# A change to a kernel

A Trainium2 kernel in Tile for eight cores. Each change is traced through the code before it is run; then its result is given, and at the end why.

## The inputs

From the reference program:

~~~python
kernel_name = 'mk_conv_seq_d1_conv_nchw512_2362bf'
_drawn_inputs = setup_float32
def setup_float32(seed: int = 0):
    np.random.seed(seed)
    _w = jnp.asarray
    def _rec_inputs():
        import jax
        import jax.numpy as jnp
        _gk = jax.random.key(0)
        x = 7.22e-05 + 1 * jax.random.normal(jax.random.fold_in(_gk, 1), (16, 512, 32, 32), jnp.float32)
        return x
    x = _rec_inputs()
    def _L0_conv_setup():
        import jax, jax.numpy as jnp
        import numpy as np
        N_HEADS = 8
        N_GROUPS = 32
        EPS = 1e-05
        key = jax.random.key(0)
        ks = jax.random.split(key, 3)
        B, C, H, W = (16, 512, 32, 32)
        x = jax.random.normal(ks[0], (B, C, H, W), dtype=jnp.float32)
        gn_w = jnp.ones((C,), dtype=jnp.float32)
        gn_b = jnp.zeros((C,), dtype=jnp.float32)
        qkv_w = jax.random.normal(ks[1], (3 * C, C), dtype=jnp.float32) * (1.0 / np.sqrt(C))
        qkv_b = jnp.zeros((3 * C,), dtype=jnp.float32)
        proj_w = jax.random.normal(ks[2], (C, C), dtype=jnp.float32) * (1.0 / np.sqrt(C))
        proj_b = jnp.zeros((C,), dtype=jnp.float32)
        return {'x': x, 'gn_w': gn_w, 'gn_b': gn_b, 'qkv_w': qkv_w, 'qkv_b': qkv_b, 'proj_w': proj_w, 'proj_b': proj_b}
    _L0_conv_all = _L0_conv_setup()
    _L0_conv_in = {k: v for k, v in _L0_conv_all.items() if k in ('gn_w', 'gn_b', 'qkv_w', 'qkv_b', 'proj_w', 'proj_b', )}
    del _L0_conv_all
    return {
        "x": x,
        "L0_conv_gn_w": _L0_conv_in["gn_w"],
        "L0_conv_gn_b": _L0_conv_in["gn_b"],
        "L0_conv_qkv_w": _L0_conv_in["qkv_w"],
        "L0_conv_qkv_b": _L0_conv_in["qkv_b"],
        "L0_conv_proj_w": _L0_conv_in["proj_w"],
        "L0_conv_proj_b": _L0_conv_in["proj_b"],
    }
def setup_float32(seed=0):
    import zlib
    import numpy as np
    out = dict(_drawn_inputs(seed))
    spreads = {'L0_conv_gn_w': (1.0, 0.6),
     'L0_conv_gn_b': (0.0, 0.1),
     'L0_conv_qkv_b': (0.0, 0.1),
     'L0_conv_proj_b': (0.0, 0.1)}
    factors = {}
    for name, (base, spread) in spreads.items():
        noise = np.random.default_rng([zlib.crc32(name.encode()), seed]).standard_normal(out[name].shape)
        drawn = base * np.exp(spread * noise) if base else spread * noise
        out[name] = jnp.asarray(drawn.astype(out[name].dtype))
    for name, factor in factors.items():
        out[name] = (out[name] * factor).astype(out[name].dtype)
    return out
def setup_inputs():
    return {k: jnp.asarray(v).astype(jnp.bfloat16) for k, v in setup_float32(0).items()}
~~~

## The kernel

This version passes the check below.

~~~python
from concourse import bass, mybir
from concourse.libnrt import PhysicalAddress, logical_to_physical_core_id, get_dma_mask_from_physical
BF = mybir.dt.bfloat16
F32 = mybir.dt.float32
ALU = mybir.AluOpType
ACTF = mybir.ActivationFunctionType
ENG = mybir.EngineType
def input_shard_spec():
    return {"x": (("core_a", "core_b", "hbm"), None, None, None)}
EPS = 1e-5
NB = 2
NQ = 4
TQ = 256
SCALE = 0.125
def kernel(tc, ins, outs):
    nc = tc.nc
    x, out = ins["x"], outs[0]
    xv = x.rearrange("b (k p) h w -> b p k (h w)", p=128)
    outv = out.rearrange("b (k p) h w -> b p k (h w)", p=128)
    outr = out.rearrange("(r b) c h w -> b r c (h w)", b=NB)
    wq_v = ins["L0_conv_qkv_w"].rearrange("(pr par th d) c -> th par d pr c", pr=4, par=2, th=3, d=64)
    wp_v = ins["L0_conv_proj_w"].rearrange("(ob p) c -> p ob c", p=128)
    bq_v = ins["L0_conv_qkv_b"].rearrange("(pr par th d) -> th pr par d", pr=4, par=2, th=3, d=64)
    with (
        tc.sbuf_pool(name="sb", bufs=1) as sb,
        tc.sbuf_pool(name="small", bufs=2) as small,
        tc.sbuf_pool(name="work", bufs=3) as work,
        tc.sbuf_pool(name="pa", bufs=5) as pa_pool,
        tc.sbuf_pool(name="pp", bufs=9) as pp,
        tc.psum_pool(name="ps_s", bufs=3) as ps_s,
        tc.psum_pool(name="ps_av", bufs=1) as ps_av,
        tc.psum_pool(name="ps_bg", bufs=1) as ps_bg,
        tc.tile_pool(name="dram", bufs=1, space=bass.MemoryType.DRAM) as dpool,
        nc.allow_non_contiguous_dma("small bias loads"),
        tc.manual_schedule(engines={ENG.PE, ENG.Activation}),
    ):
        xs = [[sb.tile([128, 1024], BF, name=f"x{b}{k}") for k in range(4)] for b in range(NB)]
        xn = [[sb.tile([128, 1024], BF, name=f"xn{b}{k}") for k in range(4)] for b in range(NB)]
        wraw = [sb.tile([128, 4, 512], BF, name=f"wraw{t}") for t in range(3)]
        wpraw = sb.tile([128, 4, 512], BF, name="wpraw")
        wT = [[sb.tile([128, 4, 128], BF, name=f"wT{t}{p}") for p in range(4)] for t in range(2)]
        wvT = sb.tile([128, 4, 512], BF, name="wvT")
        wpT = sb.tile([128, 4, 512], BF, name="wpT")
        qT = [[[sb.tile([128, 512], BF, name=f"q{b}{p}{h}") for h in range(2)] for p in range(4)] for b in range(NB)]
        kT = [[sb.tile([128, 1024], BF, name=f"k{b}{p}") for p in range(4)] for b in range(NB)]
        vv = [[sb.tile([128, 8, 65], BF, name=f"v{b}{s}") for s in range(8)] for b in range(NB)]
        ys = [[sb.tile([128, 4, TQ], BF, name=f"y{b}{t}") for t in range(NQ)] for b in range(NB)]
        ident = sb.tile([128, 128], BF, name="ident")
        gmat = sb.tile([128, 128], F32, name="gmat")
        gnrow = sb.tile([12, 128], BF, name="gnrow")
        qkvrow = sb.tile([12, 128], BF, name="qkvrow")
        bias = sb.tile([128, 24], F32, name="bias")
        bvb = sb.tile([128, 4], BF, name="bvb")
        pbias = sb.tile([128, 4], F32, name="pbias")
        mhalf = sb.tile([128, 4], F32, name="mhalf")
        scr = sb.tile([128, 1024], BF, name="scr")
        recv = [[dpool.tile([8, 512, TQ], BF, name=f"r{b}{t}") for t in range(NQ)] for b in range(NB)]
        for k in range(4):
            nc.sync.dma_start(out=xs[0][k][:], in_=xv[0][:, k, :])
        for i, nme in enumerate(("L0_conv_gn_w", "L0_conv_gn_b", "L0_conv_proj_b")):
            nc.gpsimd.dma_start(out=gnrow[4 * i:4 * i + 4, :], in_=ins[nme].rearrange("(k p) -> k p", p=128))
        for th in range(3):
            nc.gpsimd.dma_start(out=qkvrow[4 * th:4 * th + 4, :].rearrange("r (par d) -> r par d", par=2), in_=bq_v[th])
        for th in (1, 0, 2):
            for par in range(2):
                nc.sync.dma_start(out=wraw[th][64 * par:64 * par + 64], in_=wq_v[th, par])
        nc.sync.dma_start(out=wpraw[:], in_=wp_v)
        for k in range(4):
            nc.sync.dma_start(out=xs[1][k][:], in_=xv[1][:, k, :])
        nc.vector.memset(gmat[:], 1.0 / 16.0)
        nc.vector.memset(ident[:], 1.0)
        nc.vector.memset(mhalf[:], -0.5)
        nc.gpsimd.affine_select(out=ident[:], in_=ident[:], pattern=[[-1, 128]], compare_op=ALU.is_equal,
                                fill=0.0, base=0, channel_multiplier=1)
        g3 = gmat[:].rearrange("p (g j) -> p g j", j=16)
        nc.gpsimd.affine_select(out=g3, in_=g3, pattern=[[-16, 8], [0, 16]], compare_op=ALU.is_ge,
                                fill=0.0, base=0, channel_multiplier=1)
        nc.gpsimd.affine_select(out=g3, in_=g3, pattern=[[16, 8], [0, 16]], compare_op=ALU.is_ge,
                                fill=0.0, base=15, channel_multiplier=-1)
        nc.scalar.activation(mhalf[0:1, 0:1], mhalf[0:1, 0:1], ACTF.Exp, scale=0.0)
        nc.vector.memset(mhalf[0:1, 0:1], -0.5)
        def ones_cols(b):
            for s in range(8):
                nc.gpsimd.memset(vv[b][s][:, :, 64:65], 1.0)
        def copy(dst, src, b=None, act=False):
            if act:
                if b is None:
                    nc.scalar.copy(dst, src)
                else:
                    nc.scalar.activation(dst, src, ACTF.Identity, bias=b)
            elif b is None:
                nc.vector.tensor_copy(dst, src)
            else:
                nc.vector.tensor_scalar(dst, src, b, None, op0=ALU.add)
        def s_tile():
            return ps_s.tile([128, 1024], F32, name="S")
        def bg_tile():
            return ps_bg.tile([128, 512], F32, name="BG")
        def w_transpose(pt, src):
            for k in range(4):
                nc.tensor.transpose(pt[:, k], src[:, k * 128:(k + 1) * 128], ident[:])
        def w_unit(dst, src, act):
            pt = bg_tile()[:].bitcast(BF)[:, 0:512].rearrange("p (k o) -> p k o", k=4)
            w_transpose(pt, src)
            copy(dst, pt, act=act)
        def bn_block(b, k, mv):
            st = small.tile([128, 2, 6], F32, name="st")
            for h in range(2):
                nc.vector.bn_stats(st[:, h], xs[b][k][:, h * 512:(h + 1) * 512])
            nc.vector.bn_aggr(mv[:, k], st[:])
        def gn_finish(b, mv, nvar, engines):
            msq = small.tile([128, 4], F32, name="msq")
            if nvar:
                nc.vector.tensor_tensor(msq[:, 0:nvar], mv[:, 0:nvar, 0], mv[:, 0:nvar, 0], op=ALU.mult)
                nc.vector.tensor_tensor(mv[:, 0:nvar, 1], mv[:, 0:nvar, 1], msq[:, 0:nvar], op=ALU.add)
            gp = bg_tile()[:, 0:8]
            nc.tensor.matmul(gp, gmat[:], mv[:].rearrange("p n t -> p (n t)"), start=True, stop=True)
            gs = small.tile([128, 4, 2], F32, name="gs")
            nc.vector.tensor_copy(gs[:].rearrange("p n t -> p (n t)"), gp)
            a = small.tile([128, 4], F32, name="a")
            bb = small.tile([128, 4], F32, name="bb")
            nc.vector.tensor_tensor(msq[:], gs[:, :, 0], gs[:, :, 0], op=ALU.mult)
            nc.vector.tensor_tensor(a[:], gs[:, :, 1], msq[:], op=ALU.subtract)
            nc.vector.tensor_scalar(a[:], a[:], 0.0, EPS, op0=ALU.max, op1=ALU.add)
            nc.gpsimd.tensor_tensor(a[:], a[:], mhalf[:], op=ALU.pow)
            nc.vector.tensor_tensor(a[:], a[:], bias[:, 0:4], op=ALU.mult)
            nc.vector.tensor_tensor(bb[:], gs[:, :, 0], a[:], op=ALU.mult)
            nc.vector.tensor_tensor(bb[:], bias[:, 4:8], bb[:], op=ALU.subtract)
            for k in range(4):
                e = engines[k]
                if e == "act":
                    nc.scalar.activation(xn[b][k][:], xs[b][k][:], ACTF.Identity, scale=a[:, k:k + 1],
                                         bias=bb[:, k:k + 1])
                else:
                    e.tensor_scalar(xn[b][k][:], xs[b][k][:], a[:, k:k + 1], bb[:, k:k + 1],
                                    op0=ALU.mult, op1=ALU.add)
        def qk_mm(ps, b, th, p, h):
            for k in range(4):
                nc.tensor.matmul(ps, wT[th][p][:, k], xn[b][k][:, h * 512:(h + 1) * 512],
                                 start=(k == 0), stop=(k == 3))
        def qk_evac(ps, b, th, p, h, act=False):
            dst = kT[b][p][:, h * 512:(h + 1) * 512] if th else qT[b][p][h][:]
            copy(dst, ps, bias[:, 12 + 4 * th + p:13 + 4 * th + p], act)
        def v_mm(ps, b, s):
            for k in range(4):
                nc.tensor.matmul(ps, xn[b][k][:, s * 128:(s + 1) * 128], wvT[:, k, :],
                                 start=(k == 0), stop=(k == 3))
        def v_evac(ps, b, s, act=False):
            copy(vv[b][s][:, :, 0:64], ps.rearrange("p (h d) -> p h d", d=64), act=act)
        def mm(ps, u):
            (v_mm if u[0] == "v" else qk_mm)(ps, *u[1:])
        def ev(ps, u, act=False):
            (v_evac if u[0] == "v" else qk_evac)(ps, *u[1:], act=act)
        def unit(u, act=False):
            ps = bg_tile()[:]
            mm(ps, u)
            ev(ps, u, act)
        def double(u0, u1):
            ps = s_tile()
            mm(ps[:, 0:512], u0)
            mm(ps[:, 512:1024], u1)
            ev(ps[:, 0:512], u0, act=True)
            ev(ps[:, 512:1024], u1)
        def p_major(b, ts):
            return [(b, t, p, j) for p in range(4) for t in ts for j in range(4)]
        def t_major(b, ts):
            return [(b, t, p, j) for t in ts for p in range(4) for j in range(4)]
        slots = p_major(0, (0, 1)) + p_major(0, (2, 3)) + p_major(1, (0, 1)) + t_major(1, (2, 3))
        n = len(slots)
        P, av, A = {}, {}, {}
        def scores(i):
            b, t, p, j = slots[i]
            ps = s_tile()[:].rearrange("p (h s t) -> p h s t", h=2, s=2)
            for s2 in range(2):
                s = 2 * j + s2
                for h in range(2):
                    r = slice(64 * h, 64 * h + 64)
                    nc.tensor.matmul(ps[:, h, s2], kT[b][p][r, s * 128:(s + 1) * 128],
                                     qT[b][p][t // 2][r, (t % 2) * TQ:(t % 2 + 1) * TQ], start=True, stop=True)
            pt = pp.tile([128, 2, 2, TQ], BF, name="P")
            nc.scalar.activation(pt[:], ps, ACTF.Exp, scale=SCALE)
            P[i] = pt
        def attend(i):
            b, t, p, j = slots[i]
            if j == 0:
                av[0] = ps_av.tile([128, 2, 2, 65], F32, name="AV")
            acc, pt = av[0], P.pop(i)
            for s2 in range(2):
                s = 2 * j + s2
                for tt in range(2):
                    for h in range(2):
                        nc.tensor.matmul(acc[:, tt, h], pt[:, h, s2, tt * 128:(tt + 1) * 128],
                                         vv[b][s][:, 2 * p + h], start=(s == 0 and tt == 0 and h == 0),
                                         stop=(s == 7), skip_group_check=True)
            if j == 3:
                if p == 0:
                    A[b, t] = pa_pool.tile([128, 2, 512], BF, name="A")
                raw = work.tile([128, 2, 2, 65], F32, name="raw")
                nc.vector.tensor_copy(raw[:], acc[:])
                rz = small.tile([128, 4], F32, name="rz")
                rz4 = rz[:].rearrange("p (t h) -> p t h", t=2)
                nc.vector.reciprocal(rz4, raw[:, :, :, 64])
                nc.vector.tensor_tensor(
                    A[b, t][:, :, p * 128:(p + 1) * 128].rearrange("p t (h d) -> p t h d", h=2),
                    raw[:, :, :, 0:64], rz4.unsqueeze(3).to_broadcast([128, 2, 2, 64]), op=ALU.mult)
        hT = {}
        def out_transpose(b, t):
            pt = bg_tile()[:].bitcast(BF).rearrange("p (k t) -> p k t", k=4)
            for tt in range(2):
                for p in range(4):
                    nc.tensor.transpose(pt[:, p, tt * 128:(tt + 1) * 128],
                                        A[b, t][:, tt, p * 128:(p + 1) * 128], ident[:])
            h = work.tile([128, 4, TQ], BF, name="hT")
            nc.vector.tensor_copy(h[:], pt)
            hT[b, t] = h
        def out_proj(b, t, half):
            ps = bg_tile()[:].rearrange("p (o t) -> p o t", o=2)
            h = hT[b, t]
            for o2 in range(2):
                ob = 2 * half + o2
                for k in range(4):
                    nc.tensor.matmul(ps[:, o2], wpT[:, k, ob * 128:(ob + 1) * 128], h[:, k],
                                     start=(k == 0), stop=(k == 3))
            for o2 in range(2):
                ob = 2 * half + o2
                nc.vector.scalar_tensor_tensor(ys[b][t][:, ob], ps[:, o2], pbias[:, ob:ob + 1],
                                               xs[b][ob][:, t * TQ:(t + 1) * TQ], op0=ALU.add, op1=ALU.add)
        ones_cols(0)
        mv0 = sb.tile([128, 4, 2], F32, name="mv0")
        for k in range(3):
            bn_block(0, k, mv0)
        nc.scalar.activation(scr[:], xs[0][3][:], ACTF.Identity, scale=1.0 / 1024, accum_out=mv0[:, 3, 0:1])
        nc.scalar.activation(scr[:], xs[0][3][:], ACTF.Square, scale=1.0 / 32, accum_out=mv0[:, 3, 1:2])
        bp = ps_av.tile([128, 2, 2, 65], F32, name="AV")[:].rearrange("p a b c -> p (a b c)").bitcast(BF)
        nc.tensor.transpose(bp[:, 0:12], gnrow[:], ident[0:12, 0:12])
        nc.tensor.transpose(bp[:, 12:24], qkvrow[:], ident[0:12, 0:12])
        nc.scalar.copy(bias[:], bp[:, 0:24])
        nc.scalar.copy(bvb[:], bp[:, 20:24])
        pt = s_tile()[:].bitcast(BF)[:, 0:1024].rearrange("p (a k o) -> p a k o", a=2, k=4)
        for a, th in enumerate((1, 0)):
            w_transpose(pt[:, a], wraw[th][:, 0])
            nc.scalar.copy(wT[th][0][:], pt[:, a])
        gn_finish(0, mv0, 3, [nc.vector, nc.vector, "act", nc.gpsimd])
        for hp in range(2):
            pt = s_tile()[:].bitcast(BF)[:, 0:1024].rearrange("p (a k o) -> p k a o", a=2, k=4)
            for a in range(2):
                w_transpose(pt[:, :, a], wraw[2][:, 2 * hp + a])
            copy(wvT[:, :, hp * 256:(hp + 1) * 256].rearrange("p k (a o) -> p k a o", a=2), pt, act=True)
        double(("k", 0, 1, 0, 0), ("k", 0, 1, 0, 1))
        unit(("q", 0, 0, 0, 0))
        def wt(th, p):
            return lambda: w_unit(wT[th][p][:], wraw[th][:, p], True)
        def wpt(p):
            return lambda: w_unit(wpT[:, :, p * 128:(p + 1) * 128], wpraw[:, p], True)
        def pb_unit():
            pbp = bg_tile()
            for ob in range(4):
                for k in range(4):
                    nc.tensor.matmul(pbp[:, ob:ob + 1], wpT[:, k, ob * 128:(ob + 1) * 128], bvb[:, k:k + 1],
                                     start=(k == 0), stop=(k == 3))
            nc.vector.tensor_tensor(pbias[:], pbp[:, 0:4], bias[:, 8:12], op=ALU.add)
        V = lambda b, s: ("v", b, s)
        K = lambda b, p, h: ("k", b, 1, p, h)
        Q = lambda b, p, h: ("q", b, 0, p, h)
        early = [
            ((0, 1), [], (V(0, 0), V(0, 1)), [wt(1, 1), wt(0, 1)]),
            ((2, 3), [0], (V(0, 2), V(0, 3)), [lambda: unit(V(0, 4))]),
            ((4, 5), [1], (V(0, 5), V(0, 6)), [lambda: unit(V(0, 7)), wt(1, 2)]),
            ((6, 7), [2, 3, 4], (K(0, 1, 0), K(0, 1, 1)), [lambda: unit(Q(0, 1, 0)), wt(0, 2)]),
        ]
        for ss, atts, dbl, fns in early:
            for i in ss:
                scores(i)
            fns[0]()
            double(*dbl)
            for a in atts:
                attend(a)
            for f in fns[1:]:
                f()
        mv1 = sb.tile([128, 4, 2], F32, name="mv1")
        U = []
        def add(d, e, c, f):
            U.append((d, e, c, f))
        for p in (2, 3):
            if p == 3:
                add(8 * p - 4, 0, 0.25, wt(1, p))
                add(8 * p - 4, 0, 0.25, wt(0, p))
            for h in range(2):
                add(8 * p, 0, 1.05, lambda p=p, h=h: unit(K(0, p, h)))
            add(8 * p, 0, 1.05, lambda p=p: unit(Q(0, p, 0)))
        for p in range(4):
            add(26, 0, 0.25, wpt(p))
            add(32 + 8 * p, 0, 1.05, lambda p=p: unit(Q(0, p, 1)))
        add(30, 0, 0.3, pb_unit)
        for s in range(8):
            add(60 + s, 24, 1.05, lambda s=s: unit(V(1, s)))
        for p in range(4):
            for h in range(2):
                add(62 + 8 * p, 24, 1.05, lambda p=p, h=h: unit(K(1, p, h)))
            add(62 + 8 * p, 24, 1.05, lambda p=p: unit(Q(1, p, 0)))
            add(94 + 4 * p, 24, 1.05, lambda p=p: unit(Q(1, p, 1)))
        for (b, t), e, d in (((0, 0), 32, 60), ((0, 1), 36, 68), ((0, 2), 64, 90), ((0, 3), 68, 96),
                             ((1, 0), 96, 110), ((1, 1), 100, 114), ((1, 2), 116, 121)):
            add(d - 2, e, 0.55, lambda b=b, t=t: out_transpose(b, t))
            add(d - 1, e + 1, 1.05, lambda b=b, t=t: out_proj(b, t, 0))
            add(d, e + 2, 1.05, lambda b=b, t=t: out_proj(b, t, 1))
        U.sort(key=lambda u: u[0])
        i, att, credit = 8, 5, 0.0
        gn1 = False
        while i < n:
            burst = list(range(i, min(i + 3, n)))
            for s in burst:
                scores(s)
            i = burst[-1] + 1
            rate, acc = 0.0, 0.0
            for d, e, c, f in U:
                acc += c
                rate = max(rate, acc / max(d - burst[0], 3))
            credit = max(-1.5, min(credit, 1.5)) + rate * len(burst)
            todo = []
            for u in list(U):
                if (credit > 0.3 * u[2] and u[1] <= burst[0]) or u[0] < i + 3:
                    todo.append(u[3])
                    credit -= u[2]
                    U.remove(u)
            if not gn1 and i >= 12:
                gn1 = True
                for k in range(4):
                    bn_block(1, k, mv1)
                todo.insert(0, lambda: gn_finish(1, mv1, 4, [nc.gpsimd] * 4))
                ones_cols(1)
            atts = list(range(att, burst[0]))
            att = burst[0]
            seq = []
            nu, na = len(todo), len(atts)
            for idx, a in enumerate(atts):
                want = (nu * idx + na - 1) // max(na, 1)
                while nu - len(todo) < want and todo:
                    seq.append(todo.pop(0))
                seq.append(lambda a=a: attend(a))
                if slots[a][3] == 3 and todo:
                    seq.append(todo.pop(0))
            seq += todo
            for f in seq:
                f()
        for u in U:
            u[3]()
        for a in range(att, n):
            attend(a)
        b, t = NB - 1, NQ - 1
        hL = work.tile([128, 4, TQ], BF, name="hT")
        yp = [s_tile()[:].rearrange("p (o t) -> p o t", o=4) for _ in range(1)][0]
        def last_t(ps_):
            pt = bg_tile()[:].bitcast(BF).rearrange("p (k t) -> p k t", k=4)
            for tt in range(2):
                for p in ps_:
                    nc.tensor.transpose(pt[:, p, tt * 128:(tt + 1) * 128],
                                        A[b, t][:, tt, p * 128:(p + 1) * 128], ident[:])
            nc.vector.tensor_copy(hL[:, ps_[0]:ps_[-1] + 1], pt[:, ps_[0]:ps_[-1] + 1])
        last_t([0, 1, 2])
        for ob in range(4):
            nc.tensor.matmul(yp[:, ob], ident[:], xs[b][ob][:, t * TQ:(t + 1) * TQ], start=(ob % 2 == 0), stop=False,
                             skip_group_check=True)
            for k in range(3):
                nc.tensor.matmul(yp[:, ob], wpT[:, k, ob * 128:(ob + 1) * 128], hL[:, k], start=False, stop=False,
                                 skip_group_check=True)
        last_t([3])
        for ob in range(4):
            nc.tensor.matmul(yp[:, ob], wpT[:, 3, ob * 128:(ob + 1) * 128], hL[:, 3], start=False, stop=True,
                             skip_group_check=True)
        for ob in range(4):
            copy(ys[b][t][:, ob], yp[:, ob], pbias[:, ob:ob + 1], act=ob % 2 == 0)
        chunks = [(b, t) for b in range(NB) for t in range(NQ)]
        flat = [recv[b][t] for b, t in chunks]
        with tc.collective(replica_groups=[list(range(8))], shared_outs=[r[:] for r in flat], sems=len(chunks)) as cc:
            for arm in tc.SwitchCoreId([ENG.Pool]):
                rank = arm.logical % 8
                base = arm.logical - rank
                t_phys = logical_to_physical_core_id(base, arm.node_id_4)
                pa = PhysicalAddress.from_phys(t_phys, node_id=arm.node_id_4)
                if rank == 0:
                    cc.wait_entry_barrier(synchronizes=[r[:] for r in flat])
                    tot = sum(get_dma_mask_from_physical(
                        logical_to_physical_core_id(base + r, arm.node_id_4), t_phys).bit_count() for r in range(1, 8))
                    for i, (b, t) in enumerate(chunks):
                        nc.gpsimd.dma_start(outv[b, :, :, t * TQ:(t + 1) * TQ], ys[b][t][:])
                        cc.wait_inc(cc.sems[i], tot, acquire=[flat[i][:]])
                        nc.gpsimd.dma_start(outr[b, 1:8, :, t * TQ:(t + 1) * TQ], flat[i][1:8])
                else:
                    for i, (b, t) in enumerate(chunks):
                        cc.remote_dma(flat[i][rank].rearrange("(k p) t -> p k t", p=128), ys[b][t][:],
                                      remote_sem=cc.sems[i], pid=pa.pnc, routing_id=pa.rid,
                                      dma_engine_mask=get_dma_mask_from_physical(int(arm) % 128, t_phys))
~~~

## The check

Each version is built for the chip and then run in the instruction-level simulator with its race detector on. The run must end, and the outputs must be finite and agree with the reference within bounds. A version can fail by a data race, a semaphore race, a deadlock, NaN or inf, wrong values, a read of memory that it has not written, or a refusal by the build. The simulator fills memory that was never written with NaN and refuses most reads of bytes that still belong to an earlier tile. Tile gives a tile its slot at its first write; tiles of one tag take their slots in the order in which the code first writes them, while other ready work may be reordered; a deadlock over slots is found when the kernel is built.

## Change 1, to the kernel above

~~~diff
--- before.py
+++ after.py
@@ -32,7 +32,7 @@
         tc.psum_pool(name="ps_bg", bufs=1) as ps_bg,
         tc.tile_pool(name="dram", bufs=1, space=bass.MemoryType.DRAM) as dpool,
         nc.allow_non_contiguous_dma("small bias loads"),
-        tc.manual_schedule(engines={ENG.PE, ENG.Activation}),
+        tc.manual_schedule(engines={ENG.PE, ENG.Activation, ENG.DVE}),
     ):
         xs = [[sb.tile([128, 1024], BF, name=f"x{b}{k}") for k in range(4)] for b in range(NB)]
         xn = [[sb.tile([128, 1024], BF, name=f"xn{b}{k}") for k in range(4)] for b in range(NB)]
@@ -108,11 +108,10 @@
             for h in range(2):
                 nc.vector.bn_stats(st[:, h], xs[b][k][:, h * 512:(h + 1) * 512])
             nc.vector.bn_aggr(mv[:, k], st[:])
-        def gn_finish(b, mv, nvar, engines):
+            nc.vector.scalar_tensor_tensor(mv[:, k, 1:2], mv[:, k, 0:1], mv[:, k, 0:1], mv[:, k, 1:2],
+                                           op0=ALU.mult, op1=ALU.add)
+        def gn_finish(b, mv, engines):
             msq = small.tile([128, 4], F32, name="msq")
-            if nvar:
-                nc.vector.tensor_tensor(msq[:, 0:nvar], mv[:, 0:nvar, 0], mv[:, 0:nvar, 0], op=ALU.mult)
-                nc.vector.tensor_tensor(mv[:, 0:nvar, 1], mv[:, 0:nvar, 1], msq[:, 0:nvar], op=ALU.add)
             gp = bg_tile()[:, 0:8]
             nc.tensor.matmul(gp, gmat[:], mv[:].rearrange("p n t -> p (n t)"), start=True, stop=True)
             gs = small.tile([128, 4, 2], F32, name="gs")
@@ -155,11 +154,11 @@
             ps = bg_tile()[:]
             mm(ps, u)
             ev(ps, u, act)
-        def double(u0, u1):
+        def double(u0, u1, act=True):
             ps = s_tile()
             mm(ps[:, 0:512], u0)
+            ev(ps[:, 0:512], u0, act=act)
             mm(ps[:, 512:1024], u1)
-            ev(ps[:, 0:512], u0, act=True)
             ev(ps[:, 512:1024], u1)
         def p_major(b, ts):
             return [(b, t, p, j) for p in range(4) for t in ts for j in range(4)]
@@ -225,22 +224,26 @@
                 ob = 2 * half + o2
                 nc.vector.scalar_tensor_tensor(ys[b][t][:, ob], ps[:, o2], pbias[:, ob:ob + 1],
                                                xs[b][ob][:, t * TQ:(t + 1) * TQ], op0=ALU.add, op1=ALU.add)
+            if half:
+                nc.sync.dma_start(outv[b, :, :, t * TQ:(t + 1) * TQ], ys[b][t][:])
         ones_cols(0)
         mv0 = sb.tile([128, 4, 2], F32, name="mv0")
-        for k in range(3):
+        for k in (0, 2, 3):
             bn_block(0, k, mv0)
-        nc.scalar.activation(scr[:], xs[0][3][:], ACTF.Identity, scale=1.0 / 1024, accum_out=mv0[:, 3, 0:1])
-        nc.scalar.activation(scr[:], xs[0][3][:], ACTF.Square, scale=1.0 / 32, accum_out=mv0[:, 3, 1:2])
+        nc.scalar.activation(scr[:], xs[0][1][:], ACTF.Identity, scale=1.0 / 1024, accum_out=mv0[:, 1, 0:1])
+        nc.scalar.activation(scr[:], xs[0][1][:], ACTF.Square, scale=1.0 / 32, accum_out=mv0[:, 1, 1:2])
         bp = ps_av.tile([128, 2, 2, 65], F32, name="AV")[:].rearrange("p a b c -> p (a b c)").bitcast(BF)
+        pt = s_tile()[:].bitcast(BF).rearrange("p (a k o) -> p a k o", a=4, k=4)
+        w_transpose(pt[:, 0], wraw[1][:, 0])
+        nc.scalar.copy(wT[1][0][:], pt[:, 0])
         nc.tensor.transpose(bp[:, 0:12], gnrow[:], ident[0:12, 0:12])
+        nc.scalar.copy(bias[:, 0:12], bp[:, 0:12])
+        gn_finish(0, mv0, [nc.vector, nc.vector, "act", nc.gpsimd])
+        w_transpose(pt[:, 2], wraw[0][:, 0])
+        nc.scalar.copy(wT[0][0][:], pt[:, 2])
         nc.tensor.transpose(bp[:, 12:24], qkvrow[:], ident[0:12, 0:12])
-        nc.scalar.copy(bias[:], bp[:, 0:24])
+        nc.scalar.copy(bias[:, 12:24], bp[:, 12:24])
         nc.scalar.copy(bvb[:], bp[:, 20:24])
-        pt = s_tile()[:].bitcast(BF)[:, 0:1024].rearrange("p (a k o) -> p a k o", a=2, k=4)
-        for a, th in enumerate((1, 0)):
-            w_transpose(pt[:, a], wraw[th][:, 0])
-            nc.scalar.copy(wT[th][0][:], pt[:, a])
-        gn_finish(0, mv0, 3, [nc.vector, nc.vector, "act", nc.gpsimd])
         for hp in range(2):
             pt = s_tile()[:].bitcast(BF)[:, 0:1024].rearrange("p (a k o) -> p k a o", a=2, k=4)
             for a in range(2):
@@ -266,7 +269,7 @@
             ((0, 1), [], (V(0, 0), V(0, 1)), [wt(1, 1), wt(0, 1)]),
             ((2, 3), [0], (V(0, 2), V(0, 3)), [lambda: unit(V(0, 4))]),
             ((4, 5), [1], (V(0, 5), V(0, 6)), [lambda: unit(V(0, 7)), wt(1, 2)]),
-            ((6, 7), [2, 3, 4], (K(0, 1, 0), K(0, 1, 1)), [lambda: unit(Q(0, 1, 0)), wt(0, 2)]),
+            ((6, 7), [2, 3, 4], (K(0, 1, 0), K(0, 1, 1)), [lambda: unit(Q(0, 1, 0)), wt(0, 2), wt(0, 3)]),
         ]
         for ss, atts, dbl, fns in early:
             for i in ss:
@@ -279,72 +282,76 @@
                 f()
         mv1 = sb.tile([128, 4, 2], F32, name="mv1")
         U = []
-        def add(d, e, c, f):
-            U.append((d, e, c, f))
+        def add(d, e, c, kind, f):
+            U.append((d, e, c, kind, f))
+        def dbl(d, e, u0, u1):
+            add(d, e, 2.1, "D", lambda: double(u0, u1, act=False))
+        add(20, 0, 0.25, "B", wt(1, 3))
         for p in (2, 3):
-            if p == 3:
-                add(8 * p - 4, 0, 0.25, wt(1, p))
-                add(8 * p - 4, 0, 0.25, wt(0, p))
-            for h in range(2):
-                add(8 * p, 0, 1.05, lambda p=p, h=h: unit(K(0, p, h)))
-            add(8 * p, 0, 1.05, lambda p=p: unit(Q(0, p, 0)))
+            dbl(8 * p - 1, 0, K(0, p, 0), K(0, p, 1))
+        dbl(15, 0, Q(0, 2, 0), Q(0, 3, 0))
+        dbl(31, 0, Q(0, 0, 1), Q(0, 1, 1))
+        dbl(47, 0, Q(0, 2, 1), Q(0, 3, 1))
         for p in range(4):
-            add(26, 0, 0.25, wpt(p))
-            add(32 + 8 * p, 0, 1.05, lambda p=p: unit(Q(0, p, 1)))
-        add(30, 0, 0.3, pb_unit)
-        for s in range(8):
-            add(60 + s, 24, 1.05, lambda s=s: unit(V(1, s)))
+            add(26, 0, 0.25, "B", wpt(p))
+        add(30, 0, 0.3, "B", pb_unit)
+        for s in range(0, 8, 2):
+            dbl(62 + s, 24, V(1, s), V(1, s + 1))
         for p in range(4):
-            for h in range(2):
-                add(62 + 8 * p, 24, 1.05, lambda p=p, h=h: unit(K(1, p, h)))
-            add(62 + 8 * p, 24, 1.05, lambda p=p: unit(Q(1, p, 0)))
-            add(94 + 4 * p, 24, 1.05, lambda p=p: unit(Q(1, p, 1)))
-        for (b, t), e, d in (((0, 0), 32, 60), ((0, 1), 36, 68), ((0, 2), 64, 90), ((0, 3), 68, 96),
-                             ((1, 0), 96, 110), ((1, 1), 100, 114), ((1, 2), 116, 121)):
-            add(d - 2, e, 0.55, lambda b=b, t=t: out_transpose(b, t))
-            add(d - 1, e + 1, 1.05, lambda b=b, t=t: out_proj(b, t, 0))
-            add(d, e + 2, 1.05, lambda b=b, t=t: out_proj(b, t, 1))
+            dbl(62 + 8 * p, 24, K(1, p, 0), K(1, p, 1))
+        for p in (0, 2):
+            dbl(62 + 8 * p, 24, Q(1, p, 0), Q(1, p + 1, 0))
+            dbl(94 + 4 * p, 24, Q(1, p, 1), Q(1, p + 1, 1))
+        for (b, t), e, d in (((0, 0), 32, 52), ((0, 1), 36, 60), ((0, 2), 64, 80), ((0, 3), 68, 88),
+                             ((1, 0), 96, 107), ((1, 1), 100, 112), ((1, 2), 116, 122)):
+            add(d - 2, e, 0.55, "B", lambda b=b, t=t: out_transpose(b, t))
+            add(d - 1, e + 1, 1.05, "B", lambda b=b, t=t: out_proj(b, t, 0))
+            add(d, e + 2, 1.05, "B", lambda b=b, t=t: out_proj(b, t, 1))
         U.sort(key=lambda u: u[0])
         i, att, credit = 8, 5, 0.0
         gn1 = False
         while i < n:
-            burst = list(range(i, min(i + 3, n)))
+            rate, acc = 0.0, 0.0
+            for d, e, c, kind, f in U:
+                acc += c
+                rate = max(rate, acc / max(d - i, 3))
+            credit = max(-3.0, min(credit, 3.0))
+            D = next((u for u in U if u[3] == "D" and u[1] <= i), None)
+            B = next((u for u in U if u[3] == "B" and u[1] <= i), None)
+            first = min((u for u in (D, B) if u), key=lambda u: u[0], default=None)
+            if D and not (D is first and (credit + 3 * rate > 1.0) or D[0] < i + 3):
+                D = None
+            if B and not (credit + 3 * rate > 0.4 * B[2] + (2.1 if D else 0) or B[0] < i + 3):
+                B = None
+            burst = list(range(i, min(i + (2 if D else 3), n)))
             for s in burst:
                 scores(s)
             i = burst[-1] + 1
-            rate, acc = 0.0, 0.0
-            for d, e, c, f in U:
-                acc += c
-                rate = max(rate, acc / max(d - burst[0], 3))
-            credit = max(-1.5, min(credit, 1.5)) + rate * len(burst)
-            todo = []
-            for u in list(U):
-                if (credit > 0.3 * u[2] and u[1] <= burst[0]) or u[0] < i + 3:
-                    todo.append(u[3])
+            credit += rate * len(burst)
+            fill = []
+            for u in (D, B):
+                if u:
+                    fill.append(u[4])
                     credit -= u[2]
                     U.remove(u)
             if not gn1 and i >= 12:
                 gn1 = True
                 for k in range(4):
                     bn_block(1, k, mv1)
-                todo.insert(0, lambda: gn_finish(1, mv1, 4, [nc.gpsimd] * 4))
+                gn_finish(1, mv1, [nc.gpsimd] * 4)
                 ones_cols(1)
-            atts = list(range(att, burst[0]))
-            att = burst[0]
-            seq = []
-            nu, na = len(todo), len(atts)
-            for idx, a in enumerate(atts):
-                want = (nu * idx + na - 1) // max(na, 1)
-                while nu - len(todo) < want and todo:
-                    seq.append(todo.pop(0))
-                seq.append(lambda a=a: attend(a))
-                if slots[a][3] == 3 and todo:
-                    seq.append(todo.pop(0))
-            seq += todo
-            for f in seq:
+            while att < burst[0]:
+                a, att = att, att + 1
+                attend(a)
+                if slots[a][3] == 3 and att < burst[0]:
+                    if fill:
+                        fill.pop(0)()
+                    elif i - att <= 6:
+                        break
+            for f in fill:
                 f()
         for u in U:
-            u[3]()
+            u[4]()
         for a in range(att, n):
             attend(a)
         b, t = NB - 1, NQ - 1
@@ -370,6 +377,7 @@
                              skip_group_check=True)
         for ob in range(4):
             copy(ys[b][t][:, ob], yp[:, ob], pbias[:, ob:ob + 1], act=ob % 2 == 0)
+        nc.sync.dma_start(outv[b, :, :, t * TQ:(t + 1) * TQ], ys[b][t][:])
         chunks = [(b, t) for b in range(NB) for t in range(NQ)]
         flat = [recv[b][t] for b, t in chunks]
         with tc.collective(replica_groups=[list(range(8))], shared_outs=[r[:] for r in flat], sems=len(chunks)) as cc:
@@ -383,9 +391,9 @@
                     tot = sum(get_dma_mask_from_physical(
                         logical_to_physical_core_id(base + r, arm.node_id_4), t_phys).bit_count() for r in range(1, 8))
                     for i, (b, t) in enumerate(chunks):
-                        nc.gpsimd.dma_start(outv[b, :, :, t * TQ:(t + 1) * TQ], ys[b][t][:])
                         cc.wait_inc(cc.sems[i], tot, acquire=[flat[i][:]])
-                        nc.gpsimd.dma_start(outr[b, 1:8, :, t * TQ:(t + 1) * TQ], flat[i][1:8])
+                        for r in range(1, 8):
+                            nc.gpsimd.dma_start(outr[b, r, :, t * TQ:(t + 1) * TQ], flat[i][r])
                 else:
                     for i, (b, t) in enumerate(chunks):
                         cc.remote_dma(flat[i][rank].rearrange("(k p) t -> p k t", p=128), ys[b][t][:],
~~~

### Trace

1. The diff, hunk by hunk.
 - `manual_schedule` adds `ENG.DVE`: VectorE now runs in code order.
 - `bn_block` forms E[x²] per block; `gn_finish` loses `nvar` and its two ops.
 - `double` evacuates half 0 before the second product, with an `act` choice.
 - `out_proj` with `half` set issues `outv` from `nc.sync` on every core.
 - Start: ScalarE takes block 1 of the statistics; `pt` becomes one S tile with a=4; `bias` is copied in two parts around `gn_finish`.
 - `early` gains `wt(0, 3)`.
 - U gains kinds D (pairs in S tiles) and B (single units in BG); at most one of each per burst. Attends may lag.
 - The last chunk is stored from `nc.sync`. In the collective arm the local store goes, and the gather becomes seven DMAs.

2. Operand check of the new op: `scalar_tensor_tensor(mv[:, k, 1:2], mv[:, k, 0:1], mv[:, k, 0:1], mv[:, k, 1:2], mult, add)` gives mean·mean+var, F32 in SBUF, all starting at partition 0. Block 1 gets the mean from `scale=1.0 / 1024` and E[x²] from Square with 1/32. All eight columns of `mv0` are written before the `gp` matmul. For `mv1`, `bn_block` runs for k=0..3. `msq` is now first written by `gs*gs`, then read. Closed.

3. Start-up PSUM. An S tile is 4096 bytes, two banks; as BF it holds 2048 elements, 4·4·128. `pt[:, 0]` covers bytes 0..1023 (first bank) and `pt[:, 2]` bytes 2048..3071 (second bank). `bp[:, 12:24]` starts at byte 24 with an even count; the Trainium skill's PSUM page says that a 2-byte transpose writes aligned word pairs, so columns 0..11 survive, and they were already copied out. `bias[:, 0:12]` is written before `gn_finish` reads columns 0..7; columns 12..23 are written before the first `double` reads 16. Closed.

4. Can three in-order engines form a cycle here? ScalarE: statistics, wT[1][0], bias, xn[0][2] (needs `a`, `bb`), wT[0][0]. VectorE: blocks 0, 2, 3, then `gs` after the PE matmul. PE: transposes, then `gp`. Every wait points back in code order. The pow on GpSimd needs `a` and `mhalf`, both written earlier in code. No cycle, provided each slot wait also points back, which steps 5 and 6 count.

5. P slots: `pp` has 9. A `scores` with 10 live P tiles would block ScalarE ahead of the attend that frees one. Early: at most 2..7 live, six. The loop leaves either `att == burst[0]` (2 or 3 live) or breaks under `elif i - att <= 6`, so at most 6 remain. The next burst adds at most 3: 9 live for 9 slots. Exactly fits; nothing hangs.

6. The other pools. S has three slots; each tile's Exp or evacuation comes before later tiles in code order. BG has one, evacuated inside each unit. AV has one, freed by the `raw` copy at j==3. A has five; that depends on the transposes, followed in step 8.

7. The scheduler, by hand. Fill runs after the burst's scores, so is any q or k read before it exists?
 - i=8: rate 4.2/7=0.6, D=K(0,2); burst 8,9; credit -0.9.
 - i=10: rate 41.55/78=0.533; 0.70 is below 1, no D; B=wt(1,3); burst 10..12; credit 0.45; `gn_finish(1)`.
 - i=13: Q(0,2,0)/Q(0,3,0) is forced, 15<16; burst 13,14; also wpt(0). Scores 16 comes later. Its weights were both made in `early`.
 - i=15: -0.50+1.60=1.10, D=K(0,3); wT[1][3] was made at i=10. Burst 15,16.
 - i=17: 0.02, nothing. i=20, 23, 26: the remaining wpt units.
 - i=29: 31<32 forces Q(0,0,1)/Q(0,1,1), and pb_unit with it, after all four wpt; burst 29,30. Scores 32, the first reader of half 1, follows.
 - i=31: Q(0,2,1)/Q(0,3,1), well before slot 48.

8. Middle. i=33..48: the six units of chunks (0,0) and (0,1). i=51, 53, 55: V(1,0..1), K(1,0), Q(1,0,0)/Q(1,1,0); i=57, 59, 61: the other V pairs. Scores 64 is in burst 63..65, so all precede it. K(1,1) at i=66 precedes 72; K(1,2) at 68 and Q(1,2,0) at 73 precede 80; K(1,3) at 81 precedes 88. Half 1 of batch 1 has d=94 and 102 against first readers 96 and 104; forcing begins at i=92 and 100, and a three-slot burst from 91 or 99 still leaves 94,95 or 102,103 for the D burst. A tiles: (0,0) and (0,1) are freed at i=33 and 42, (0,2) at 66, so at most four or five are live. Closed.

9. Does a lagging attend let `out_transpose` read an incomplete A? (0,0) finishes at slot 27. Eligible from i=32, where att is at least 26; fill runs only after an attend with j==3, the first being 27, or after the loop. The same margin holds for 36/31, 64/59, 68/63, 96/91, 100/95 and 116/111. If the loop breaks, fill is empty. It holds with no slack. Projections sort after their transpose.

10. PSUM in `double`: halves lie in different banks, so ScalarE or VectorE reading half 0 beside the matmul into half 1 does not collide under the PSUM page's bank rule.

11. Output. Half 1's store follows both halves of `ys` in code, and Tile tracks them. Rows `outv[b]` are batches 0..1; `outr[b, r]` for r=1..7 are batches 2r+b, disjoint. Other cores now store into their own `outs[0]`; the remote copies into `recv` imply that rank 0's `out` is the collected one and each core's tensor is local. The seven gathers follow `cc.wait_inc(... acquire=[flat[i][:]])` on the same queue and have matching [512, 256] shapes. `ys` is only read by both the store and the remote DMA.

12. Weighing: no fault was found. The riskiest new piece is the attend lag, closed by `elif i - att <= 6`, which keeps nine P tiles at most and every A complete; the non-zero ranks' stores into `out` carry the remaining doubt. The forecast is a pass.

Verdict before the run: it passes the check (chance of passing: 83 in 100).

### Result

The version passed the check.

## Why change 1 passed

A near version read memory that it had not written, or went out of bounds:

~~~text
concourse.bass_interp.WorkerFailure: Worker process crashed during simulation: 1 (exit code 1), 2 (exit code 1), 3 (exit code 1), 4 (exit code 1), 5 (exit code 1), 6 (exit code 1), 7 (exit code 1), 8 (exit code 1)
Worker 1 raised RuntimeError: Attempt to read data for sbuf tensor wT03_145 (id: 29) accessed memory that's uninitialized
(The other workers' errors are in this exception's `raised`, and on stderr.)
~~~

From that version to this one:

~~~diff
--- before.py
+++ after.py
@@ -270,5 +270,5 @@
             ((2, 3), [0], (V(0, 2), V(0, 3)), [lambda: unit(V(0, 4))]),
             ((4, 5), [1], (V(0, 5), V(0, 6)), [lambda: unit(V(0, 7)), wt(1, 2)]),
-            ((6, 7), [2, 3, 4], (K(0, 1, 0), K(0, 1, 1)), [lambda: unit(Q(0, 1, 0)), wt(0, 2)]),
+            ((6, 7), [2, 3, 4], (K(0, 1, 0), K(0, 1, 1)), [lambda: unit(Q(0, 1, 0)), wt(0, 2), wt(0, 3)]),
         ]
         for ss, atts, dbl, fns in early:
@@ -288,5 +288,4 @@
             add(d, e, 2.1, "D", lambda: double(u0, u1, act=False))
         add(20, 0, 0.25, "B", wt(1, 3))
-        add(20, 0, 0.25, "B", wt(0, 3))
         for p in (2, 3):
             dbl(8 * p - 1, 0, K(0, p, 0), K(0, p, 1))
~~~

The place that could most easily have broken is the paired unit `dbl(15, 0, Q(0, 2, 0), Q(0, 3, 0))`. It computes a q block of p=3 early, so it reads `wT[0][3]` when the first forced pair runs.

Here `wt(0, 3)` stands in the last entry of `early`, and `for f in fns[1:]: f()` runs it before the loop begins. Recounted: at i=8 K(0,2) runs, at i=10 `wt(1,3)`, and at i=13 the Q pair, because 15 < 16. The transpose and copy into `wT[0][3]` come earlier in code.

The near version instead had `add(20, 0, 0.25, "B", wt(0, 3))`. At most one B unit joins a burst, so `wt(1,3)` takes i=10. At i=13 credit 0.46 plus 3·0.7 passes 2.2, so `wt(0,3)` does join the Q pair, but `for u in (D, B)` puts the pair first. Its matmul reads the tile before the copy writes it: "sbuf tensor wT03_145 ... uninitialized" names that tile.

The rule comes from the code and the message: a read traced before the first write has no producer to wait for, and a deadline of 20 does not guarantee that the write comes ahead of a reader with deadline 15.

On a chip. No chip run of this version is shown, and a pass in the simulator leaves that open.

The trace in hindsight. The forecast was right. Step 7 decided it: it ran the scheduler to i=13 and closed the read with "Its weights were both made in `early`", the line in which the near version differs.

Step 8 has two false figures. "(0,2) at 66": at i=66 the sum is about 2.14, below 2.32, so only K(1,1) runs; the transpose of (0,2) comes at i=75. "K(1,3) at 81": at i=81 the first unit is the second projection of (0,2), d=80, and 86 < 84 fails; K(1,3) is forced at i=84. It still precedes slot 88, and four A tiles are live at most.

Step 9's "It holds with no slack" is false too, on the safe side: any `att` from 24 to 27 reaches its first j==3 at slot 27, and `att` is at least 26, so two slots are spare. In step 11 the shared queue is not what orders the gathers: `cc.wait_inc` as called here only declares the count, and the gathers wait for it because they read `flat[i]`, the buffer in `acquire=`.

The pass settles step 12's doubt about the other ranks' stores for the simulator.

To carry over. When units are paired or moved in a deadline-driven work list, run the list by hand and check that each unit's weights are written earlier in code than its first reader, including the order within one burst.
